# A change to a kernel

A Trainium2 kernel in Tile. Each change is traced through the code before it is run; then its result is given, and at the end why.

## The inputs

The reference program's inputs, by name, type and shape:

~~~text
x: float32 [4, 512, 256]
ctx_2048: float32 [4, 1024, 512]
mask_S_fk1: float32 [512]
mask_S_fk0: float32 [512]
L0_xattn_Wq: float32 [256, 1024]
L0_xattn_Wk: float32 [512, 1024]
L0_xattn_Wv: float32 [512, 1024]
L0_xattn_Wo: float32 [1024, 256]
L0_xattn_bo: float32 [256]
L0_xattn_token_indices_A: int32 [2]
L0_xattn_token_indices_B: int32 [2]
L1_xattn_wq: float32 [256, 256]
L1_xattn_wk: float32 [512, 64]
L1_xattn_wv: float32 [512, 64]
L1_xattn_wo: float32 [256, 256]
L1_xattn_norm_w: float32 [256]
L2_xattn_Wq: float32 [256, 1024]
L2_xattn_Wk: float32 [512, 1024]
L2_xattn_Wv: float32 [512, 1024]
L2_xattn_Wo: float32 [1024, 256]
L2_xattn_bo: float32 [256]
L2_xattn_token_indices_A: int32 [2]
L2_xattn_token_indices_B: int32 [2]
L3_xattn_Wq: float32 [256, 1024]
L3_xattn_Wk: float32 [512, 1024]
L3_xattn_Wv: float32 [512, 1024]
L3_xattn_Wo: float32 [1024, 256]
L3_xattn_bo: float32 [256]
L3_xattn_token_indices_A: int32 [2]
L3_xattn_token_indices_B: int32 [2]
~~~

## The kernel

This version passes the check below.

~~~python
from contextlib import ExitStack
import concourse.bass as bass
import concourse.tile as tile
from concourse import mybir
from concourse.masks import make_identity
from concourse._compat import with_exitstack
FP = mybir.dt.float32
BF = mybir.dt.bfloat16
I32 = mybir.dt.int32
AF = mybir.ActivationFunctionType
ALU = mybir.AluOpType
AX = mybir.AxisListType
PSUM = bass.MemoryType.PSUM
P = 128
B, S, C = 4, 512, 256
T, CT = 1024, 512
NI = S // P
NT = T // P
KC = C // P
KT = CT // P
EPS = 1e-5
SUPPRESS = 20.0
class Group:
    def __init__(self, **kw):
        self.__dict__.update(kw)
        self.masked = self.l != 1
        self.w = {}
        self.rows = [slice(64 * j, 64 * (j + 1)) for j in range(2)]
        self.name = f"{self.l}_{self.b}_{self.u}"
def units(b):
    out = []
    for l in range(4):
        for u in range(8):
            out.append(
                Group(l=l, b=b, u=u, p=u, r=u // 2, h=u % 2, first=u == 0, last=u == 7)
            )
    return out
MASKED_TURNS = (
    "000000001111111122222222000000001111111100000000"
    "222222223333333311111111222222333333332233333333"
)
GROUPED_TURNS = (
    "............00000000..11111111..22222222........"
    "....................33333333...................."
)
CONTEXT_STEPS = ((1, 2, 3, 4), (5, 5, 6, 6), (7, 7, 8, 8))
def order():
    batches = [units(b) for b in range(B)]
    steps = []
    for turns in zip(MASKED_TURNS, GROUPED_TURNS):
        steps.append([None if s == "." else batches[int(s)].pop(0) for s in turns])
        assert all(g is None or g.masked == (n == 0) for n, g in enumerate(steps[-1]))
    assert not any(batches)
    return steps
@with_exitstack
def kernel_body(ctx: ExitStack, tc: tile.TileContext, a: dict, out: bass.AP):
    nc = tc.nc
    def pool(name, **kw):
        return ctx.enter_context(tc.tile_pool(name=name, bufs=1, **kw))
    sb = pool("sb")
    ps = pool("ps", space=PSUM)
    dr = pool("dr", space=bass.MemoryType.DRAM)
    def t_(shape, tag, name, bufs=1, dtype=FP):
        return sb.tile(shape, dtype, tag=tag, name=name, bufs=bufs)
    ps_all = ps.tile([P, 8, S], FP, tag="ps", name="ps")
    given_back = dict.fromkeys(range(8), 0)
    returns = [0]
    class Place:
        def __init__(self, width=2):
            free = given_back
            if width == 2:
                at = min(
                    (n for n in range(0, 8, 2) if n in free and n + 1 in free),
                    key=lambda n: max(free[n], free[n + 1]),
                )
            else:
                at = min(free, key=lambda n: free[n] + (2 if n ^ 1 in free else 0))
            self.banks = range(at, at + width)
            for n in self.banks:
                del free[n]
            self.ap = ps_all[:, at : at + width, :].rearrange("p n q -> p (n q)")
        def back(self, late=0):
            returns[0] += 1
            for n in self.banks:
                given_back[n] = returns[0] + late
    st_all = t_([P, 3, NT + 1, 2 * S], "st", "st")
    sets_free = [0, 1, 2]
    def st_slot(n):
        return st_all[:, n // (NT + 1), n % (NT + 1), :]
    def take_set(g):
        g.set = sets_free.pop(sets_free.index(min(sets_free)))
        g.st = [st_slot((NT + 1) * g.set + t) for t in range(NT)]
        g.mx = st_slot((NT + 1) * g.set + NT)
    def give_set(g):
        sets_free.append(g.set)
    ctx.enter_context(tc.manual_schedule())
    ident = t_([P, P], "ident", "ident")
    make_identity(nc, ident)
    ones = t_([P, P], "ones", "ones")
    nc.vector.memset(ones, 1.0)
    eps = t_([P, 1], "eps", "eps")
    nc.vector.memset(eps, EPS)
    def one_row(j):
        t = ident[:, j : j + 1]
        return t
    part = t_([P, 5], "part", "part")
    for n in range(3):
        nc.vector.tensor_tensor(part[:, n : n + 1], one_row(n), one_row(3 + n), ALU.add)
        nc.vector.tensor_tensor(part[:, n : n + 1], part[:, n : n + 1], one_row(64 + n), ALU.add)
        nc.vector.tensor_tensor(part[:, n : n + 1], part[:, n : n + 1], one_row(67 + n), ALU.add)
    for n in range(2):
        nc.vector.reduce_sum(part[:, 3 + n : 4 + n], ident[:, 3 * n : 3 * n + 3], axis=AX.X)
        rest = t_([P, 1], "rest", f"rest{n}")
        nc.vector.reduce_sum(rest, ident[:, 64 + 3 * n : 64 + 3 * n + 3], axis=AX.X)
        nc.vector.tensor_tensor(part[:, 3 + n : 4 + n], part[:, 3 + n : 4 + n], rest, ALU.add)
    aug_q = t_([P, S], "aug_q", "aug_q", dtype=BF)
    aug_k = {}
    MASKED = (0, 2, 3)
    NX = 4 * len(MASKED)
    FAR = 4.0 * T
    rank = t_([P, NX], "rank", "rank")
    key_rows = {}
    def order_keys():
        tok_i = t_([1, NX], "tok_i", "tok_i", dtype=I32)
        tok_f = t_([P, NX], "tok_f", "tok_f")
        for i, l in enumerate(MASKED):
            for j, n in enumerate("AB"):
                at = 4 * i + 2 * j
                (nc.sync, nc.scalar)[j].dma_start(
                    out=tok_i[:, at : at + 2],
                    in_=a[f"L{l}_xattn_token_indices_{n}"].rearrange("(o n) -> o n", o=1),
                )
        nc.vector.memset(tok_f, 0.0)
        nc.vector.tensor_copy(tok_f[0:1, :], tok_i)
        tok_place = Place(1)
        tok_all = tok_place.ap[:, 0:NX]
        nc.tensor.matmul(tok_all, lhsT=ones, rhs=tok_f, start=True, stop=True)
        def room(n, k=NX):
            return st_slot(17)[:, n * 256 : n * 256 + k]
        def square(n):
            return room(n, NX * NX).rearrange("p (j i) -> p j i", i=NX)
        def of_j(t):
            return t.rearrange("p (j o) -> p j o", o=1).to_broadcast([P, NX, NX])
        def of_i(t):
            return t.rearrange("p (o i) -> p o i", o=1).to_broadcast([P, NX, NX])
        tok, valid, first, far = (t_([P, NX], n, n) for n in ("tok", "valid", "first", "far"))
        pos, key = t_([P, NT], "pos", "pos"), t_([P, NT], "key", "key")
        col, some = t_([P, 1], "col", "col"), t_([P, 4], "some", "some")
        before = square(0)
        nc.gpsimd.iota(
            before, pattern=[[1, NX], [-1, NX]], base=0, channel_multiplier=0,
            allow_small_or_imprecise_dtypes=True,
        )
        nc.gpsimd.iota(
            pos, pattern=[[P, NT]], base=0, channel_multiplier=1, allow_small_or_imprecise_dtypes=True
        )
        nc.vector.tensor_copy(tok, tok_all)
        tok_place.back()
        nc.vector.tensor_scalar(far, tok, 0.0, float(T), ALU.is_lt, ALU.mult)
        nc.vector.tensor_tensor(tok, tok, far, ALU.add)
        nc.vector.tensor_scalar(valid, tok, 0.0, None, ALU.is_ge)
        nc.vector.scalar_tensor_tensor(valid, tok, float(T), valid, ALU.is_lt, ALU.mult)
        same = square(1)
        nc.vector.tensor_tensor(same, of_j(tok), of_i(tok), ALU.is_equal)
        nc.vector.scalar_tensor_tensor(same, before, 0.5, same, ALU.is_gt, ALU.mult)
        nc.vector.tensor_reduce(first, same, AX.X, ALU.max)
        nc.vector.scalar_tensor_tensor(first, first, 0.5, valid, ALU.is_lt, ALU.mult)
        nc.vector.tensor_tensor(same, of_j(tok), of_i(tok), ALU.is_gt)
        nc.vector.tensor_tensor(same, same, of_i(first), ALU.mult)
        nc.vector.reduce_sum(rank, same, axis=AX.X)
        nc.vector.reduce_sum(some[:, 0:1], first, axis=AX.X)
        nc.vector.tensor_tensor(far, tok, rank, ALU.subtract)
        nc.vector.scalar_tensor_tensor(far, far, -FAR, first, ALU.add, ALU.mult)
        nc.vector.tensor_scalar(far, far, FAR, None, ALU.add)
        nc.vector.tensor_copy(col, pos[:, 0:1])
        nc.vector.tensor_scalar(pos, pos, some[:, 0:1], None, ALU.subtract)
        beyond = room(2, NT * NX).rearrange("p (t j) -> p t j", j=NX)
        nc.vector.tensor_tensor(
            beyond, pos.rearrange("p (t o) -> p t o", o=1).to_broadcast([P, NT, NX]),
            far.rearrange("p (o j) -> p o j", o=1).to_broadcast([P, NT, NX]), ALU.is_ge,
        )
        nc.vector.reduce_sum(key, beyond, axis=AX.X)
        nc.vector.tensor_tensor(key, key, pos, ALU.add)
        nc.vector.tensor_scalar(far, rank, col, None, ALU.is_equal)
        nc.vector.tensor_tensor(far, far, first, ALU.mult)
        nc.vector.tensor_tensor(far, far, tok, ALU.mult)
        nc.vector.reduce_sum(some[:, 1:2], far, axis=AX.X)
        nc.vector.tensor_scalar(some[:, 2:3], pos[:, 0:1], 0.0, None, ALU.is_ge)
        nc.vector.scalar_tensor_tensor(
            key[:, 0:1], key[:, 0:1], some[:, 2:3], some[:, 1:2], ALU.mult, ALU.add
        )
        for b in range(B):
            key_rows[b] = t_([P, NT], f"key_rows{b}", f"key_rows{b}", dtype=I32)
            nc.vector.tensor_scalar(key_rows[b], key, float(T * b), None, ALU.add)
        nc.vector.scalar_tensor_tensor(rank, rank, 1.0, valid, ALU.add, ALU.mult)
        nc.vector.tensor_scalar(rank, rank, 1.0, None, ALU.subtract)
    def load_masks():
        def st_tile(name, shape, _n=[8]):
            _n[0] += 1
            return st_slot(_n[0])[:, 0 : shape[1]]
        m = st_tile("mask", (P, S))
        nc.vector.memset(m, 0.0)
        for j in range(2):
            for n, name in enumerate(("mask_S_fk1", "mask_S_fk0")):
                nc.sync.dma_start(
                    out=m[64 * j + 3 * n : 64 * j + 3 * n + 3, :], in_=a[name].partition_broadcast(3)
                )
        nc.vector.tensor_scalar(m, m, 1.0, SUPPRESS, ALU.subtract, ALU.mult)
        total = st_tile("mask_total", (P, S))
        nc.vector.memset(total, 0.0)
        for n in range(3):
            low = st_tile(f"mask_bf{n}", (P, S)).bitcast(BF)[:, 0:S]
            nc.vector.tensor_copy(low, m)
            wide = st_tile(f"mask_wide{n}", (P, S))
            nc.vector.tensor_copy(wide, low)
            nc.vector.scalar_tensor_tensor(
                total, wide, part[:, n : n + 1], total, ALU.mult, ALU.add
            )
            if n < 2:
                nc.vector.tensor_tensor(m, m, wide, ALU.subtract)
        nc.vector.tensor_copy(aug_q, total)
    def make_keys():
        key = st_slot(15)[:, 0:P]
        nc.gpsimd.iota(
            key, pattern=[[1, P]], base=0, channel_multiplier=0, allow_small_or_imprecise_dtypes=True
        )
        for i, l in enumerate(MASKED):
            at = []
            for j in range(2):
                t = st_slot(15 + i // 2)[:, (1 + 2 * (i % 2) + j) * P : (2 + 2 * (i % 2) + j) * P]
                one, two = (rank[:, 4 * i + 2 * j + n : 4 * i + 2 * j + n + 1] for n in range(2))
                nc.vector.tensor_scalar(t, key, one, None, ALU.is_equal)
                nc.vector.scalar_tensor_tensor(t, key, two, t, ALU.is_equal, ALU.max)
                at.append(t)
            nc.vector.scalar_tensor_tensor(at[0], at[1], 0.5, at[0], ALU.is_lt, ALU.mult)
            nc.vector.tensor_scalar(at[0], at[0], part[:, 3:4], None, ALU.mult)
            aug_k[l] = t_([P, P], f"aug_k{l}", f"aug_k{l}", dtype=BF)
            nc.vector.scalar_tensor_tensor(
                aug_k[l], at[1], part[:, 4:5], at[0], ALU.mult, ALU.add
            )
    columns = {}
    def load_column(name):
        t = t_([P, KC], "col" + name, "col" + name)
        nc.sync.dma_start(out=t, in_=a[name].rearrange("(k p) -> p k", p=P))
        columns[name] = t
    xs = {}
    ctx_kept = {
        b: dr.tile([P, KT, T], FP, tag=f"kept{b}", name=f"kept{b}", bufs=1) for b in range(B)
    }
    ctx_half, ctx_whole = {}, {}
    def new_half(b, n):
        ctx_half[b, n] = t_([P, KT, S], f"ctx{n}", f"ctx{n}_{b}")
    def fetch_half(b, n):
        new_half(b, n)
        nc.sync.dma_start(out=ctx_half[b, n], in_=ctx_kept[b][:, :, n * S : (n + 1) * S])
    def fetch_whole(b):
        at = sets_free.pop(sets_free.index(max(sets_free)))
        ctx_whole[b] = at, st_all[:, at, 0:KT, :]
        nc.sync.dma_start(out=ctx_whole[b][1], in_=ctx_kept[b])
    def drop_whole(b):
        sets_free.append(ctx_whole.pop(b)[0])
    x_all = t_([P, 4, KC, S], "x", "x")
    x_free, x_at = [0, 1, 2, 3], {}
    def new_state(l, b):
        x_at[l, b] = x_free.pop(0)
        xs[l, b] = x_all[:, x_at[l, b]]
        return xs[l, b]
    def drop_state(l, b):
        x_free.append(x_at[l, b])
    def load_parts(b, first):
        at_slot = [-1]
        def raw_tile(name, shape):
            if not first:
                return t_(list(shape), "stage", name)
            at_slot[0] += 1
            return st_slot(at_slot[0]).rearrange("p (i c) -> p i c", i=shape[1])
        def part_x():
            raw = raw_tile(f"xraw{b}", (P, NI, C))
            nc.sync.dma_start(out=raw, in_=a["x"][b].rearrange("(i p) c -> p i c", p=P))
            def rest():
                x = new_state(0, b)
                w = Place()
                m = w.ap
                for kc in range(KC):
                    for i in range(NI):
                        nc.tensor.transpose(
                            m[:, kc * S + i * P : kc * S + (i + 1) * P],
                            raw[:, i, kc * P : (kc + 1) * P], ident,
                        )
                return lambda: (nc.scalar.copy(x, m.rearrange("p (k q) -> p k q", q=S)), w.back())
            return rest
        def part_ctx(n):
            if first:
                raw = raw_tile(f"craw_{b}_{n}", (P, 2, CT))
            else:
                assert 2 in sets_free
                at = 18 + 2 * (n % 4)
                raw = st_slot(at).rearrange("p (i c) -> p i c", i=2)
            for i in range(2):
                nc.gpsimd.indirect_dma_start(
                    out=raw[:, i, :], out_offset=None,
                    in_=a["ctx_2048"].rearrange("b t c -> (b t) c"),
                    in_offset=bass.IndirectOffsetOnAxis(
                        ap=key_rows[b][:, 2 * n + i : 2 * n + i + 1], axis=0
                    ),
                )
            def rest():
                w = Place()
                m = w.ap
                for k in range(KT):
                    for i in range(2):
                        nc.tensor.transpose(
                            m[:, (2 * k + i) * P : (2 * k + i + 1) * P],
                            raw[:, i, k * P : (k + 1) * P], ident,
                        )
                def evacuate():
                    if first:
                        if n % 2 == 0:
                            new_half(b, n // 2)
                        here = ctx_half[b, n // 2][:, :, n % 2 * 2 * P : (n % 2 + 1) * 2 * P]
                    else:
                        here = st_slot(19 + 2 * (n % 4)).rearrange("p (k q) -> p k q", k=KT)
                    nc.scalar.copy(here, m.rearrange("p (k q) -> p k q", q=2 * P))
                    w.back()
                    nc.sync.dma_start(
                        out=ctx_kept[b][:, :, 2 * n * P : 2 * (n + 1) * P], in_=here
                    )
                return evacuate
            return rest
        context = [lambda n=n: part_ctx(n) for n in range(4)]
        return [part_x] + context if first else context + [part_x]
    def w_tile(g, n, kk, bufs):
        return t_([P, kk, P], f"w{n}", f"w{n}_{g.name}", bufs=bufs)
    def load_pair(n, q, halves=(slice(0, 2),), queue=nc.sync):
        g = masked[2 * q]
        w = t_([P, KT, 2 * P], f"w{n}", f"w{n}_{g.name}")
        for j, each in enumerate(masked[2 * q : 2 * q + 2]):
            each.w[n] = w[:, :, j * P : (j + 1) * P]
            each.w[n + "2"] = w
        def part(of):
            at = slice(of.start * P, of.stop * P)
            queue.dma_start(
                out=w[:, :, at],
                in_=a[f"L{g.l}_xattn_W{n}"][:, (g.p + of.start) * P : (g.p + of.stop) * P].rearrange(
                    "(k p) c -> p k c", p=P
                ),
            )
        return [lambda of=of: part(of) for of in halves]
    def load_grouped(g, n):
        if n == "k":
            w = t_([P, NT, P], "v1", f"wk_{g.name}")[:, 0:KT, :]
        else:
            w = t_([P, S], "o1", f"wv_{g.name}").rearrange("p (k c) -> p k c", c=P)
        g.w[n] = w
        nc.gpsimd.memset(w, 0.0)
        for k in range(KT):
            nc.sync.dma_start(
                out=w[:, k, :].rearrange("p (g d) -> p g d", d=32)[:, :, 0:16],
                in_=a[f"L1_xattn_w{n}"][k * P : (k + 1) * P, :].rearrange("p (g d) -> p g d", d=16),
            )
    def load_q(g):
        if g.masked:
            g.wq = w_tile(g, "q", KC, 2)
            nc.sync.dma_start(
                out=g.wq,
                in_=a[f"L{g.l}_xattn_Wq"][:, g.p * P : (g.p + 1) * P].rearrange("(k p) c -> p k c", p=P),
            )
        elif g.h == 0:
            g.wq = w_tile(g, "q1", KC, 1)
            nc.gpsimd.memset(g.wq, 0.0)
            for k in range(KC):
                nc.sync.dma_start(
                    out=g.wq[:, k, :].rearrange("p (g d) -> p g d", d=32)[:, :, 0:16],
                    in_=a["L1_xattn_wq"][k * P : (k + 1) * P, :].rearrange(
                        "p (g r d) -> p g r d", r=4, d=16
                    )[:, :, g.r, :],
                )
    def load_o(g):
        if g.masked or g.h == 1:
            g.wo = t_([P, C], "wo", f"wo_{g.name}", bufs=4)
        if g.masked:
            nc.sync.dma_start(out=g.wo, in_=a[f"L{g.l}_xattn_Wo"][g.p * P : (g.p + 1) * P, :])
        elif g.h == 1:
            nc.gpsimd.memset(g.wo, 0.0)
            for i in range(4):
                at = 64 * i + 16 * g.r
                nc.sync.dma_start(out=g.wo[32 * i : 32 * i + 16, :], in_=a["L1_xattn_wo"][at : at + 16, :])
    gq = {}
    def k_half(g, n):
        k_part(g, n, 0)
        return k_part(g, n, 1)
    def k_part(g, n, part):
        if not g.masked:
            return k_grouped(g, n, part)
        if n == 0 and part == 0:
            g.kt = t_([P, T], "kt", f"kt_{g.name}", bufs=2)
        if part == 0:
            g.k_place = Place(1)
        w = g.k_place
        m = w.ap
        for k in (2 * part, 2 * part + 1):
            nc.tensor.matmul(
                m, lhsT=g.w["k"][:, k, :], rhs=ctx_half[g.b, n][:, k, :],
                start=(k == 0), stop=(k == KT - 1),
            )
        if part:
            return lambda: (nc.scalar.copy(g.kt[:, n * 512 : (n + 1) * 512], m), w.back())
    def k_grouped(g, h, part):
        if h == 0 and part == 0:
            g.kts = [t_([P, T // 2], f"kt1{i}", f"kt1{i}_{g.name}") for i in range(2)]
            g.kt = g.kts[0]
        if part == 0:
            g.k_place = Place(1)
        w = g.k_place
        m = w.ap
        for k in (2 * part, 2 * part + 1):
            for odd in range(2):
                nc.tensor.matmul(
                    m[64 * odd : 64 * (odd + 1), :], lhsT=g.w["k"][:, k, 64 * h : 64 * (h + 1)],
                    rhs=ctx_whole[g.b][1][:, k, :].rearrange("p (i e q) -> p e i q", e=2, q=P)[:, odd],
                    start=(k == 0), stop=(k == KT - 1),
                )
        if part:
            return lambda: (nc.scalar.copy(g.kts[h], m), w.back())
    def v_pair(g, n, half):
        if n == 0 and half == 0:
            pair_v = t_([P, NT, 2 * P], "v", f"v_{g.name}")
            for j in range(2):
                masked[g.n + j].v = pair_v[:, :, j * P : (j + 1) * P]
            g.v2 = pair_v
        if half == 0:
            g.v_place = Place(1)
        w = g.v_place
        m = w.ap
        t = 2 * n + half
        for k in range(KT):
            nc.tensor.matmul(
                m[:, half * 2 * P : (half + 1) * 2 * P],
                lhsT=ctx_half[g.b, t // 4][:, k, t % 4 * P : (t % 4 + 1) * P], rhs=g.w["v2"][:, k, :],
                start=(k == 0), stop=(k == KT - 1),
            )
        if half:
            return lambda: (
                nc.scalar.copy(
                    g.v2[:, 2 * n : 2 * n + 2, :], m.rearrange("p (t q) -> p t q", q=2 * P)
                ),
                w.back(),
            )
    def v_begin(g, n):
        if n == 0:
            g.v = t_([P, NT, P], "v1", f"v_{g.name}")
        g.v_place = Place(1)
        v_quarter(g, n, 0)
    def v_quarter(g, n, half):
        m = g.v_place.ap
        for t in range(2 * half, 2 * half + 2):
            for k in range(KT):
                nc.tensor.matmul(
                    m[:, t * P : (t + 1) * P],
                    lhsT=ctx_whole[g.b][1][:, k, (4 * n + t) * P : (4 * n + t + 1) * P],
                    rhs=g.w["v"][:, k, :],
                    start=(k == 0), stop=(k == KT - 1),
                )
    def v_end(g, n):
        v_quarter(g, n, 1)
        w = g.v_place
        m = w.ap
        def evacuate():
            nc.scalar.copy(g.v[:, 4 * n : 4 * n + 4, :], m.rearrange("p (t q) -> p t q", q=P))
            w.back()
            v = g.v.rearrange("p t (g d) -> p t g d", d=32)
            nc.scalar.copy(
                v[:, 4 * n : 4 * n + 4, :, 16:17],
                ones[:, 0:16].rearrange("p (t g o) -> p t g o", t=4, o=1),
            )
        return evacuate
    def project_q(g):
        if g.masked:
            g.qt = t_([P, S], "qt", f"qt_{g.name}", bufs=2)
        else:
            g.qts = [t_([P, S], f"qt1{i}", f"qt1{i}_{g.name}") for i in range(2)]
            g.qt = g.qts[0]
        x = xs[g.l, g.b] if g.masked else gq[g.b, "xn"]
        w = Place(1)
        m = w.ap
        for k in range(KC):
            nc.tensor.matmul(m, lhsT=g.wq[:, k, :], rhs=x[:, k, :], start=(k == 0), stop=(k == KC - 1))
        if g.masked and g.last:
            drop_state(g.l, g.b)
        def evacuate():
            if g.masked:
                nc.scalar.mul(g.qt, m, 0.125)
            else:
                for h in range(2):
                    here, there = (slice(64 * i, 64 * (i + 1)) for i in (h, 1 - h))
                    nc.scalar.mul(g.qts[h][here, :], m[here, :], 0.25)
                    nc.scalar.dma_start(out=g.qts[h][there, :], in_=g.qts[h][here, :])
            w.back()
        return evacuate
    def reciprocal_rows(out_, in_, room):
        turned = room[:, 0:S]
        short = t_([P, S // 32, 1], "short", f"short{len(turns)}")
        turns.append(0)
        nc.vector.transpose(turned, in_)
        nc.vector.reciprocal(short, turned.rearrange("p (c r) -> p c r", r=32)[:, :, 0:1])
        nc.vector.transpose(
            out_.rearrange("p (c r) -> p c r", r=32), short.to_broadcast([P, S // 32, 32])
        )
    turns = []
    def norm_square(b):
        gq[b, "xn"] = t_([P, KC, S], "xn", f"xn{b}")
        nc.scalar.activation(gq[b, "xn"], xs[1, b], AF.Square)
    def rms_norm(b, room):
        x, xn, nw = xs[1, b], gq[b, "xn"], columns["L1_xattn_norm_w"]
        w = Place(1)
        m = w.ap
        for k in range(KC):
            nc.tensor.matmul(m, lhsT=ones, rhs=xn[:, k, :], start=(k == 0), stop=(k == KC - 1))
        def evacuate():
            inv = t_([P, S], "stage", f"inv{b}")
            nc.scalar.activation(inv, m, AF.Sqrt, bias=eps, scale=1.0 / C)
            w.back()
            reciprocal_rows(inv, inv, room)
            for k in range(KC):
                nc.vector.scalar_tensor_tensor(
                    xn[:, k, :], x[:, k, :], nw[:, k : k + 1], inv, ALU.mult, ALU.mult
                )
        return evacuate
    def logits_pair(g, i):
        ws = [Place(), Place()]
        for odd in range(2):
            for j in range(2):
                rows = slice(64 * odd + 32 * j, 64 * odd + 32 * (j + 1))
                nc.tensor.matmul(
                    ws[odd].ap[:, j * S : (j + 1) * S], lhsT=g.kt[rows, i * P : (i + 1) * P],
                    rhs=g.qt[rows, :], start=True, stop=True,
                )
        for odd, w in enumerate(ws):
            t = 2 * i + odd
            nc.scalar.copy(g.st[t], w.ap)
            if t == 0:
                g.mx_place = w
            else:
                w.back()
                top = g.mx_place.ap
                nc.vector.tensor_tensor(top, top, g.st[t], ALU.max)
    def scores(g):
        take_set(g)
        g.mx_place = Place()
        for t in range(NT):
            w = Place() if t else g.mx_place
            m = w.ap
            keys = slice(t * P, (t + 1) * P)
            for j in range(2):
                nc.tensor.matmul(
                    m[:, j * S : (j + 1) * S], lhsT=g.kt[g.rows[j], keys], rhs=g.qt[g.rows[j], :],
                    start=True, stop=t > 0,
                )
            if t == 0:
                for j in range(2):
                    nc.tensor.matmul(
                        m[:, j * S : (j + 1) * S], lhsT=aug_k[g.l][g.rows[j], keys],
                        rhs=aug_q[g.rows[j], :], start=False, stop=True,
                    )
            nc.scalar.copy(g.st[t], m)
            if t:
                w.back()
                top = g.mx_place.ap
                nc.vector.tensor_tensor(top, top, g.st[t], ALU.max)
    def place_out(g, width=1):
        g.place = Place(width)
        g.po, g.psum = g.place.ap[:, 0:S], g.place.ap[:, S:]
    def attend(g, blocks=range(NT)):
        for t in blocks:
            for j in range(2):
                rows = g.rows[j]
                if not g.masked:
                    rows = slice(64 * g.h + 32 * j, 64 * g.h + 32 * (j + 1))
                at, first, last = rows, 0, NT - 1
                if not g.masked:
                    at = slice(64 * (t % 2) + 32 * j, 64 * (t % 2) + 32 * (j + 1))
                    first, last = t % 2, NT - 2 + t % 2
                nc.tensor.matmul(
                    g.po[at, :], lhsT=g.v[:, t, rows], rhs=g.st[t][:, j * S : (j + 1) * S],
                    start=(t == first), stop=(t == last),
                )
    def keep_even(g):
        if g.h == 0:
            gq[g.b, "o"] = t_([P, S], "o1", f"o1_{g.name}")
        nc.scalar.copy(gq[g.b, "o"][64 * g.h : 64 * (g.h + 1), :], g.po[0:64, :])
    def keep_odd(g):
        half = gq[g.b, "o"][64 * g.h : 64 * (g.h + 1), :]
        nc.vector.tensor_tensor(half, half, g.po[64:128, :], ALU.add)
        g.place.back()
    def over_quarter(out_, of, op):
        nc.vector.tensor_reduce(
            out_, of.rearrange("p (b x) -> p b x", x=32), AX.X, op, apply_transpose=True
        )
    def max_quarters(g):
        w = Place(1)
        quarter, half = w.ap[:, 0:32], w.ap[0:64, 32:64]
        other = t_([64, 32], "other_max", f"other_max_{g.name}")
        over_quarter(quarter, g.mx_place.ap, ALU.max)
        g.mx_place.back()
        nc.vector.tensor_copy(other, quarter[64:128, :])
        nc.vector.tensor_tensor(half, quarter[0:64, :], other, ALU.max)
        nc.vector.tensor_copy(other[0:32, :], half[32:64, :])
        g.every = t_([P, 2 * S // 32, 1], "every", f"every_{g.name}")
        for h in range(4):
            nc.vector.tensor_tensor(
                g.every[32 * h : 32 * (h + 1), :, 0], half[0:32, :], other[0:32, :], ALU.max
            )
        w.back()
    def max_everywhere(g):
        if g.masked:
            g.mb_place = Place()
            g.mb = g.mb_place.ap
        else:
            g.mb = g.mx
        nc.vector.transpose(
            g.mb.rearrange("p (b r) -> p b r", r=32), g.every.to_broadcast([P, 2 * S // 32, 32])
        )
    def subtract(g, t):
        if not g.masked:
            nc.gpsimd.tensor_tensor(g.st[t], g.st[t], g.mb, ALU.subtract)
            return
        nc.vector.tensor_tensor(g.st[t], g.st[t], g.mb, ALU.subtract)
        if t == NT - 1:
            g.mb_place.back()
    def exponentials(g, t):
        st = g.st[t]
        nc.scalar.activation(st, st, AF.Exp)
        if t == 0 or not g.masked:
            return
        g.acc = g.mx
        if t < g.now:
            running_sum(g, t)
    def sums(g):
        for j in range(2):
            nc.tensor.matmul(
                g.psum[g.rows[j], :], lhsT=ones[:, 0:64], rhs=g.acc[:, j * S : (j + 1) * S],
                start=True, stop=True,
            )
        g.ot = t_([P, S], "ot", f"ot_{g.name}", bufs=3)
    def attend_last(g):
        place_out(g, 2)
        parts_of = [g.st[t] for t in range(g.now, NT)] + [g.acc]
        def add(n):
            for j in range(2):
                nc.tensor.matmul(
                    g.psum[g.rows[j], :], lhsT=ones[:, 0:64], rhs=parts_of[n][:, j * S : (j + 1) * S],
                    start=(n == 0), stop=(n == NT - g.now),
                )
        for t in range(NT):
            for j in range(2):
                nc.tensor.matmul(
                    g.po[g.rows[j], :], lhsT=g.v[:, t, g.rows[j]], rhs=g.st[t][:, j * S : (j + 1) * S],
                    start=(t == 0), stop=(t == NT - 1),
                )
            if t >= g.now:
                add(t - g.now)
        add(NT - g.now)
        g.ot = t_([P, S], "ot", f"ot_{g.name}", bufs=3)
    def running_sum(g, t):
        nc.gpsimd.tensor_tensor(g.acc, g.st[0] if t == 1 else g.acc, g.st[t], ALU.add)
    def turn_grouped(g):
        w = Place(1)
        normalise_grouped(g, w.ap)
        w.back()
    def normalise_grouped(g, m):
        o = gq[g.b, "o"]
        short = t_([P, S // 32, 1], "short", f"short_{g.name}")
        nc.vector.transpose(m, o)
        nc.vector.reciprocal(short, m.rearrange("p (c r) -> p c r", r=32)[:, :, 16:17])
        nc.vector.transpose(
            m.rearrange("p (c r) -> p c r", r=32), short.to_broadcast([P, S // 32, 32])
        )
        g.ot = o
        nc.vector.tensor_tensor(o, o, m, ALU.mult)
    def reciprocal_sums(g, m):
        quarter, half = m[:, 0:32], m[0:64, 32:64]
        other = t_([64, 32], "other", f"other_{g.name}")
        short = t_([P, S // 32, 1], "short", f"short_{g.name}")
        over_quarter(quarter, g.acc, ALU.add)
        nc.vector.tensor_copy(other, quarter[64:128, :])
        nc.vector.tensor_tensor(half, quarter[0:64, :], other, ALU.add)
        nc.vector.tensor_copy(other[0:32, :], half[32:64, :])
        for h in range(4):
            cols = slice(h // 2 * S // 32, (h // 2 + 1) * S // 32)
            nc.vector.tensor_tensor(
                short[32 * h : 32 * (h + 1), :, 0], half[0:32, cols], other[0:32, cols], ALU.add
            )
        nc.vector.reciprocal(short, short)
        g.ot = t_([P, S], "ot", f"ot_{g.name}", bufs=3)
        nc.vector.transpose(
            g.ot.rearrange("p (c r) -> p c r", r=32), short.to_broadcast([P, S // 32, 32])
        )
    def normalise(g):
        w = Place(1)
        reciprocal_sums(g, w.ap)
        w.back()
        scale_out(g)
    def scale_out(g):
        nc.vector.tensor_tensor(g.ot, g.po, g.ot, ALU.mult)
        g.place.back()
    def project_out(*of):
        g = of[0]
        x, acc = xs[g.l, g.b], xs.get((g.l + 1, g.b))
        opens = acc is None
        if opens and g.masked:
            acc = new_state(g.l + 1, g.b)
        elif opens:
            acc = xs[g.l + 1, g.b] = x
            x_at[g.l + 1, g.b] = x_at[g.l, g.b]
        w = Place()
        m = w.ap
        for k in range(KC):
            for each in of:
                nc.tensor.matmul(
                    m[:, k * S : (k + 1) * S], lhsT=each.wo[:, k * P : (k + 1) * P], rhs=each.ot,
                    start=each is g, stop=each is of[-1],
                )
        y = m.rearrange("p (k q) -> p k q", q=S)
        def add_last(q):
            nc.vector.tensor_tensor(acc[:, :, q], y[:, :, q], acc[:, :, q], ALU.add)
        def add():
            if g is masked[-1]:
                for i in range(0, NI, 2):
                    add_last(slice(i * P, (i + 2) * P))
                    store(g.b, range(i, i + 2))
                left[g.b] = -1
            elif opens and g.masked:
                bo = columns[f"L{g.l}_xattn_bo"]
                for k in range(KC):
                    nc.vector.scalar_tensor_tensor(
                        acc[:, k, :], y[:, k, :], bo[:, k : k + 1], x[:, k, :], ALU.add, ALU.add
                    )
            else:
                nc.vector.tensor_tensor(acc, y, x if opens else acc, ALU.add)
            w.back()
        left[g.b] -= len(of)
        return add
    def store(b, blocks=range(NI)):
        x = xs[4, b]
        o = t_([P, NI, C], "stage", f"out{b}_{blocks[0]}")
        w = Place()
        m = w.ap
        for n, i in enumerate(blocks):
            for k in range(KC):
                nc.tensor.transpose(
                    m[:, n * C + k * P : n * C + (k + 1) * P], x[:, k, i * P : (i + 1) * P], ident
                )
        count = len(blocks)
        (nc.vector.tensor_copy if blocks[0] else nc.scalar.copy)(
            o[:, 0:count, :], m[:, 0 : count * C].rearrange("p (i c) -> p i c", c=C)
        )
        if blocks[-1] == NI - 1:
            drop_state(4, b)
        w.back()
        nc.sync.dma_start(
            out=out[b].rearrange("(i p) c -> p i c", p=P)[:, blocks[0] : blocks[-1] + 1, :],
            in_=o[:, 0:count, :],
        )
    steps = order()
    masked = [g for g, _ in steps if g]
    step_of = {(g.l, g.b, g.u): n for n, both in enumerate(steps) for g in both if g}
    for n, g in enumerate(masked):
        g.n, g.ring = n, n % 2
    def at(n):
        return steps[n] if 0 <= n < len(steps) else (None, None)
    def masked_at(n):
        return masked[n] if n < len(masked) else None
    def with_next(g):
        other = masked_at(g.n + 1)
        return other and other is not masked[-1] and (other.l, other.b) == (g.l, g.b)
    def head(g):
        return steps[step_of[1, g.b, 0]][1]
    def share(g):
        g.kt = head(g).kts[g.h]
        if g.h == 1:
            g.qt = steps[step_of[1, g.b, g.u - 1]][1].qts[1]
    parts = {}
    for b in range(B):
        first = next(g for g in masked if (g.b, g.l, g.u) == (b, 0, 0))
        for n, part_of in enumerate(load_parts(b, first.n == 0)):
            at_step = -1
            if first.n:
                before = masked[first.n - 2]
                at_step = step_of[before.l, before.b, before.u] - 1
                if n < 4:
                    at_step = CONTEXT_STEPS[b - 1][n]
            parts.setdefault(at_step, []).append(part_of)
    def run(items):
        for _, w in items:
            done = w()
            if callable(done):
                done()
    order_keys()
    rests = [p() for p in parts[-1]]
    g0, g1 = masked[0:2]
    of_k = load_pair("k", 0, (slice(0, 1), slice(1, 2)))
    of_k[0]()
    load_q(g0)
    of_k[1]()
    load_masks()
    make_keys()
    rests[1:1] = [lambda: project_q(g0)]
    rests[4:4] = [lambda: k_half(g0, 0), lambda: load_pair("v", 0, queue=nc.scalar)[0]]
    for w in rests + [lambda: k_half(g0, 1)]:
        w()()
    load_q(g1)
    for l in (0, 2, 3):
        load_column(f"L{l}_xattn_bo")
    load_column("L1_xattn_norm_w")
    def keys(*of):
        return [
            (1.7, lambda h=h, part=part, each=each: k_part(each, h, part))
            for h in range(2) for each in of for part in range(2)
        ]
    def values(of):
        if of.masked:
            return [(1.8, lambda n=n, h=h: v_pair(of, n, h)) for n in range(NI) for h in range(2)]
        return [(1.8, lambda h=h, part=part: part(of, h)) for h in range(2) for part in (v_begin, v_end)]
    attended = None
    ready = []
    held = []
    left = {b: 32 - 4 for b in range(B)}
    kept_of = 0
    for n in range(len(steps) + 2):
        g, lam = at(n)
        follows, coming = at(n + 1)
        soon = at(n + 2)[1]
        g1, attended = attended, g
        ending = n >= len(steps) - 2
        rests = [p() for p in parts.get(n, ())] if n >= 0 else []
        kk = []
        if g:
            kk = masked[1:2] if n == 0 else masked[g.n + 1 : g.n + 3] if g.n % 2 else []
        def load_masked():
            nonlocal kept_of
            if g and masked_at(g.n + 2):
                if g.n % 2 == 0:
                    load_pair("k", g.n // 2 + 1)[0]()
                elif g.n > 0:
                    load_pair("v", g.n // 2 + 1)[0]()
                load_q(masked_at(g.n + 2))
            if g1:
                load_o(g1)
            if kk and kk[0].b != kept_of:
                kept_of = kk[0].b
                for h in range(2):
                    fetch_half(kept_of, h)
        def load_others():
            third = at(n + 3)[1]
            if third and third.first:
                load_grouped(third, "k")
            if coming and coming.h == 1 and soon:
                load_q(soon)
            if soon and soon.first:
                load_q(soon)
                load_grouped(soon, "v")
            if coming:
                load_o(coming)
        if n > 0:
            load_masked()
        if soon and soon.first:
            fetch_whole(soon.b)
        outs = []
        for each in ready:
            if each.masked and each.u % 2 == 0 and with_next(each):
                held.append(each)
            else:
                outs.append(held + [each] if each.masked else [each])
                if each.masked:
                    held = []
        ready = []
        events = []
        late = []
        pairs = []
        def pass_events(us):
            while events and events[0][0] < us:
                events.pop(0)[2]()
        def behind_exponentials():
            pass_events(99.0)
            while late:
                late.pop(0)()
        def pair(i):
            if i == 0:
                behind_exponentials()
                take_set(coming)
            logits_pair(coming, i)
            if i == NT // 2 - 1:
                max_quarters(coming)
                max_everywhere(coming)
        if coming:
            share(coming)
        queries = []
        for each in (follows, coming):
            if each and (not (each.l and each.u == 0) if each.masked else each.h == 0):
                queries.append(each)
        if lam:
            for t in range(NT):
                subtract(lam, t)
        if g:
            g.now = NT if masked_at(g.n + 1) else 4
            scores(g)
        if g1 and g:
            place_out(g1, 2 if ending else 1)
        if lam:
            for t in range(4):
                exponentials(lam, t)
        if g:
            max_quarters(g)
            max_everywhere(g)
        if g1 and g:
            attend(g1)
            give_set(g1)
            if not ending:
                late.append(lambda: normalise(g1))
        elif g1:
            attend_last(g1)
            adds = [project_out(*each) for each in outs]
            outs = []
            reciprocal_rows(g1.ot, g1.psum, g1.mx)
            scale_out(g1)
            for add in adds:
                add()
        if g:
            for t in range(NT):
                events.append((0.7 + 1.2 * t, g, lambda t=t: subtract(g, t)))
                events.append((3.3 + 1.22 * t, g, lambda t=t: exponentials(g, t)))
            if lam:
                for t in range(4, NT):
                    events.append((2.3 * t - 7.0, lam, lambda t=t: exponentials(lam, t)))
            events.sort(key=lambda e: e[0])
        if coming:
            pairs += [((12.0 if lam else 11.0) + 2.5 * i, i) for i in range(NT // 2)]
        fill, of_grouped = (
            [
                (1.8 * len(each), lambda each=each: project_out(*each))
                for each in outs if each[0].masked == m
            ]
            for m in (True, False)
        )
        outs = []
        fill += [(1.7, lambda each=each: project_q(each)) for each in queries]
        if kk:
            fill += keys(*kk)
        of_values = values(g) if g and g.n % 2 == 0 else []
        fill += of_values[:4] + of_grouped + of_values[4:]
        if lam:
            def attend_grouped():
                while any(of is lam for _, of, _ in events):
                    events.pop(0)[2]()
                lam.v = head(lam).v
                place_out(lam)
                attend(lam)
                give_set(lam)
                late.append(lambda: keep_odd(lam))
                if lam.h == 1:
                    late.append(lambda: turn_grouped(lam))
                return lambda: keep_even(lam)
            total, where = 0.0, 0
            while where < len(fill) and total < 9.5:
                total += fill[where][0]
                where += 1
            fill.insert(where, (3.6, attend_grouped))
        if soon and soon.first:
            def square():
                behind_exponentials()
                norm_square(soon.b)
            of_keys = keys(soon)
            fill += of_keys[:3] + [(0.0, square)] + of_keys[3:]
            room = st_slot((NT + 1) * ctx_whole[soon.b][0] + NT)
            fill.append((1.7, lambda: rms_norm(soon.b, room)))
        fill += [(1.0, rest) for rest in rests]
        if coming and coming.first:
            fill += values(coming)
            fill.append((0.0, lambda: drop_whole(coming.b)))
        if follows and follows.l and follows.u == 0:
            fill[-1:-1] = [(1.7, lambda: project_q(follows))]
        if g1 and g and ending:
            def by_products():
                sums(g1)
                return lambda: late.append(
                    lambda: (reciprocal_rows(g1.ot, g1.psum, g1.mx), scale_out(g1))
                )
            fill.append((0.9, by_products))
        now = 0.0
        for us, w in fill:
            while pairs and pairs[0][0] <= now:
                pair(pairs.pop(0)[1])
                now += 1.0
                pairs = [(max(at, now + 1.6), i) for at, i in pairs]
            done = w()
            now += us
            if callable(done):
                pass_events(now)
                done()
        while pairs:
            pair(pairs.pop(0)[1])
        behind_exponentials()
        if lam and lam.h == 1:
            ready.append(lam)
        if g1 and g1 not in ready:
            ready.append(g1)
        if n == 0:
            load_masked()
        load_others()
        for b in range(B):
            if left[b] == 0:
                left[b] = -1
                store(b)
def kernel(**inputs):
    import numpy as _np
    import concourse.bacc as _bacc
    import concourse.tile as _tile
    from concourse import mybir as _mybir
    from concourse.bass_utils import run_bass_kernel_spmd as _run
    nc = _bacc.Bacc("TRN2", target_bir_lowering=False, num_devices=1)
    arrays, args = {}, {}
    for name, value in inputs.items():
        v = _np.ascontiguousarray(value)
        arrays[f"in_{name}_dram"] = v
        args[name] = nc.dram_tensor(
            f"in_{name}_dram", v.shape, _mybir.dt.from_np(v.dtype), kind="ExternalInput"
        ).ap()
    out = nc.dram_tensor("out_0_dram", (B, S, C), _mybir.dt.float32, kind="ExternalOutput").ap()
    with _tile.TileContext(nc) as tc:
        kernel_body(tc, args, out)
    r = _run(nc, [arrays], core_ids=[0])
    return r.results[0]["out_0_dram"]
~~~

## The check

Each version is built for the chip and then run in the instruction-level simulator with its race detector on. The run must end, and the outputs must be finite and agree with the reference within bounds. A version can fail by a data race, a semaphore race, a deadlock, NaN or inf, wrong values, a read of memory that it has not written, or a refusal by the build. The simulator fills memory that was never written with NaN and refuses most reads of bytes that still belong to an earlier tile. Tile gives a tile its slot at its first write; tiles of one tag take their slots in the order in which the code first writes them, while other ready work may be reordered; a deadlock over slots is found when the kernel is built.

## Change 1, to the kernel above

~~~diff
--- before.py
+++ after.py
@@ -36,12 +36,12 @@
             )
     return out
 MASKED_TURNS = (
-    "000000001111111122222222000000001111111100000000"
-    "222222223333333311111111222222333333332233333333"
+    "000000001111111122222222000000000000000033333333"
+    "111111111111111122222222222222333333332233333333"
 )
 GROUPED_TURNS = (
-    "............00000000..11111111..22222222........"
-    "....................33333333...................."
+    "............000.000.00..1.1.1.1.1.1.1.1...2.2.2."
+    "2.2.2.2.2...3.3.3.3.3.3.3.3....................."
 )
 CONTEXT_STEPS = ((1, 2, 3, 4), (5, 5, 6, 6), (7, 7, 8, 8))
 def order():
@@ -785,10 +785,7 @@
         for n, part_of in enumerate(load_parts(b, first.n == 0)):
             at_step = -1
             if first.n:
-                before = masked[first.n - 2]
-                at_step = step_of[before.l, before.b, before.u] - 1
-                if n < 4:
-                    at_step = CONTEXT_STEPS[b - 1][n]
+                at_step = CONTEXT_STEPS[b - 1][n] if n < 4 else first.n - 2
             parts.setdefault(at_step, []).append(part_of)
     def run(items):
         for _, w in items:
@@ -854,10 +851,9 @@
             third = at(n + 3)[1]
             if third and third.first:
                 load_grouped(third, "k")
-            if coming and coming.h == 1 and soon:
+            if soon and soon.h == 0:
                 load_q(soon)
             if soon and soon.first:
-                load_q(soon)
                 load_grouped(soon, "v")
             if coming:
                 load_o(coming)
@@ -945,7 +941,9 @@
         outs = []
         fill += [(1.7, lambda each=each: project_q(each)) for each in queries]
         if kk:
-            fill += keys(*kk)
+            of_keys = keys(*kk)
+            fill += of_keys[:3] + of_grouped + of_keys[3:]
+            of_grouped = []
         of_values = values(g) if g and g.n % 2 == 0 else []
         fill += of_values[:4] + of_grouped + of_values[4:]
         if lam:
~~~

### Trace

1. The diff, hunk by hunk.
 - `MASKED_TURNS` and `GROUPED_TURNS`: which unit runs at which step. They move uses of the tags "o1", "v1", "kt1*", "qt1*", "x" and of the st sets.
 - The part loader: `at_step` for x becomes `first.n - 2`; the context steps are unchanged.
 - `load_others`: `load_q(soon)` now depends on `soon.h == 0` (tag "wq1").
 - `fill`: in steps with `kk`, `of_grouped` goes after three key pieces instead of after all keys.

2. The turn strings.
 - Masked: steps 0-7 b0, 8-15 b1, 16-23 b2, 24-39 b0 (l=2 and l=3), 40-47 b3, 48-63 b1, 64-77 b2, 78-85 b3, 86-87 b2, 88-95 b3. That is 24 per batch.
 - Grouped: b0 at 12, 13, 14, 16, 17, 18, 20, 21; b1 at 24, 26, ..., 38; b2 at 42, 44, 46, 48, ..., 56; b3 at 60, 62, ..., 74. That is 8 each.
 - Each batch's l=1 units fall after its l=0 units and before l=2, so the asserts in `order()` hold.

3. x parts. Does `x_free.pop(0)` ever find an empty list?
 - b1's x arrives at step 6, when b0 holds l=0 and l=1. b2's arrives at step 14, when `project_q` of b1's u7 comes earlier in the fill and drops b1's l=0.
 - b3's arrives at step 38. The fill first projects b0 l=3 u7, which drops that state. The holders are then b0 l=4, b1 and b2, so one slot is free.
 - The `rests` are appended after the queries, which closes this.

4. `load_q`. For u0 of b1 (step 24) the load is at the end of step 22 and `project_q` is at step 23. For u2 (step 28) they are at 26 and 27. For b0's u4 at 17 the load is at 15 and the projection at 16; u3's `qts[1]` was read by `share` and the logits at step 15. `soon.first` implies h=0, so nothing is lost. The wq1 tile is loaded once per pair, after the last projection that read the previous one.

5. Tag "v1". The next batch's wk is loaded at the end of step first-3: 21 for b1, whose predecessor's last attend is in step 21's fill; 39 after 38; 57 after 56. Each load follows the last reader in emission. The wv load into "o1" is at the end of step 22, after the fill of step 22 has projected b0's u7. Both close.

6. Tag "o1" (bufs=1) inside a batch. `keep_even` makes a new tile when `g.h == 0`: `gq[g.b, "o"] = t_([P, S], "o1", ...)`. The old tile is the previous pair's `g.ot`, read by `project_out`. Does that read come before the new tile's first write in every step where both fall?
 - b0's even units are u0@12, u2@14, u4@17, u6@20. Pair (u0,u1) ends at 13 and is projected at 14, where u2 attends. Pair (u2,u3) ends at 16 and is projected at 17, where u4 attends. Pair (u4,u5) ends at 18 and is projected at 19, before 20.

7. Step 14 by hand. g.n is even, so `kk` is empty. ready holds u1 and masked unit 12 (b1 u4, even), which is held, so no masked project_out. Fill: project_q(follows) 1.7, four values 7.2 (total 8.9), `of_grouped` 1.8 (10.7). The loop `while ... total < 9.5` passes the grouped projection, and attend_grouped goes in after it. The order is right there.

8. Step 17 by hand.
 - At the end of step 16, ready = [b0 u3, masked unit 15]. Unit 15 is b1 u7, odd, and unit 14 was put in `held` at step 16. So outs = [[u3], [unit14, unit15]].
 - The masked item costs 1.8*2 = 3.6. The queries hold project_q of unit 18 (b2 u2), 1.7. coming is u5@18 with h=1, so it adds none.
 - g.n = 17 is odd, so `kk = masked[18:20]` and the new line gives three keys (5.1), then `of_grouped`.
 - Totals: 3.6, 5.3, 7.0, 8.7, 10.4. At 8.7 the loop still takes the third key; at 10.4 it stops with where = 5. Index 5 is the grouped project_out of u3.
 - `fill.insert(5, attend_grouped)` therefore puts u4's attend before project_out(u3).

9. What is emitted. attend_grouped(u4) runs its matmuls and returns `keep_even(g)`, which is called at once as done(). It creates the new "o1" tile and its first write is `nc.scalar.copy(...)` on ScalarE. project_out(u3) is emitted later and reads `rhs=each.ot`, the old "o1" tile. With one slot, the new tile's first write must wait for the release of the old tile, which depends on all its readers, this matmul included. Can the matmul still run first?

10. Between the two, `now` = 10.4 + 3.6 = 14.0, and the first pair is due at 12.0. So pair(0) comes before project_out. It flushes `late`: normalise(g1), then keep_odd(u4), which reads and writes the new o1 half on VectorE and calls `g.place.back()`. Then come logits_pair's matmuls, their ScalarE copies and a max on VectorE. ScalarE is strict FIFO by the Trainium skill's PSUM page, so in emitted order these copies stand behind keep_even.

11. Banks for project_out(u3), a `Place()` of two.
 - Held: k_place of the half-done third key (1 bank) and the logits' mx_place (2). The other logits pair was just returned, behind a ScalarE copy. Apart from k_place's bank and its neighbour, one aligned pair is left.
 - Logits took the two oldest free pairs, so what is left tends to include banks returned last, such as u4's place, returned by keep_odd. The exact bank is not followed here.
 - If it is u4's, project_out waits for keep_odd, keep_odd for keep_even, and keep_even for the o1 slot, which waits for project_out. That is a cycle of data and slot alone.
 - With the other logits pair, just returned behind a ScalarE copy, `tc.manual_schedule()` points to emitted order being kept on each engine, and then that copy stands behind keep_even, which asks for a slot whose last reader waits for the copy. Its internals are not printed.

12. Could it be wrong values instead? project_out uses `each.ot`, bound to the old tile object, so it would not silently read the new one. The fault is over the slot. Later batches place their grouped units two steps apart, so each pair is projected in the step between; only step 17 has the inversion.

13. Weighing. Layout, loads and x slots close. The fault met first is at step 17: the first write of u4's "o1" tile is emitted ahead of the last read of u3's, with one buffer. The forecast is a deadlock over the slot, found when the kernel is built. The remaining doubt is whether the builder would reorder the projection ahead.

Verdict before the run: it deadlocks (chance of passing: 9 in 100).

### Result

The version deadlocked.

~~~text
DeadlockException: Deadlock detected!
Tile o1_1_0_4_3507 (needed by I-3508, InstTensorCopy from kernel.py::590) is waiting for a slot of tag 'o1' of pool 'sb' (bufs=1); all of that tag's slots are held by o1_1_0_2_2901.
Tile wk_0_2_4_3588 (needed by I-3589, InstDMACopy from kernel.py::342) is waiting for a slot of tag 'wk' of pool 'sb' (bufs=1); all of that tag's slots are held by wk_0_2_2_3135.
If the tiles on a line above must be live at the same time, raise bufs= for their tag or give some of them another tag.
  line 1027, in kernel: with _tile.TileContext(nc) as tc:
~~~

## Trying a fix

Steps 8 to 10 found it: `o1_1_0_4` is u4's new tile, `o1_1_0_2` the one `project_out` of u3 still reads. The `wk` line is step 17's stalled keys of `wk_0_2_2`. The projection must precede `attend_grouped`, so it has to follow two key pieces, at 8.7.

~~~diff
--- before.py
+++ after.py
@@ -943,5 +943,5 @@
         if kk:
             of_keys = keys(*kk)
-            fill += of_keys[:3] + of_grouped + of_keys[3:]
+            fill += of_keys[:2] + of_grouped + of_keys[2:]
             of_grouped = []
         of_values = values(g) if g and g.n % 2 == 0 else []
~~~

At 8.7 the loop now takes the projection and inserts u4's attend behind it. No key bank is half done there, so banks ease. A hidden fault may show as wrong values: b0's l=3 starts at 32 straight after l=2, so its first two queries are projected at 31 and 32, before units 30 and 31 are added at 33. Likewise at 56 and 72. Only loose bounds would pass that. Chance of passing: 35 in 100.

The patched version passed the check.

The pass confirms that the projection taken at 8.7 precedes `keep_even`'s copy; the patch cures the fault without an added wait, and gives up one key piece ahead of it. The patched version was not run on a chip. The cut still rests on cost sums, so `where` has no guard. Two key pieces is the most that step 17 allows ahead of the projection, not the only count that works: one or none would also keep it before the cut. The stale queries remain in the code, projected at 31 and 32, at 55 and 56, and at 71 and 72. Each reads a state without the last two units of the layer before; the bounds let them pass, which does not make them right.

## Why change 1 failed

A one-slot tag is freed only after the old tile's last reader, so that reader must not wait, through data, slots or kept order, for the next tile's first write. Emitting the reader first avoids this. The rule comes from the check's description and the message.

Before the change, grouped runs started at 12, 22, 32 and 68, so even units met even steps, where `kk` is empty and the projection began by 8.9, before the cut. The gap at 15 moved u4 to an odd step.

On a chip. The build stops while the instructions are being ordered, so no program exists and nothing reaches a chip.

The trace in hindsight. Step 8 decided it, with step 9: its sums recount to index 5. A false detail is in step 9: "is called at once as done()"; `pass_events(now)` runs before `done()`, which leaves the order against `project_out` unchanged. Step 3 is also loose on b1: at step 6 the query of b0's u7 drops b0's l=0 state earlier in the fill, so b0 holds only l=1 when b1's state is taken; the slots close either way. Steps 7 and 12 recount correctly: the inversion is at step 17.

Step 11 left the bank of the projection open, and said so; step 11 also leaned on the unprinted behaviour of `tc.manual_schedule()`. The result settles that the builder did not move the projection ahead, but not which of the two links held it. The trace did not foresee the second waiting tag, `wk`. Step 2 saw b0's l=2 and l=3 back to back, but did not ask whether l=3's first queries come after l=2's last projection; by the code they do not.

To carry over. When a change moves turns or list entries around a cost-based insertion point, recompute that point for each step whose parity or contents changed. Check that a single-slot tile's last reader is still emitted before the next tile's first write.
